# A change to a kernel

A Trainium2 kernel in Tile for eight cores. Each change is traced through the code before it is run; then its result is given, and at the end why.

## The inputs

From the reference program:

~~~python
kernel_name = 'mk_adj_preln_d2_adj_r2_da2dc6'
_drawn_inputs = setup_float32
def setup_float32(seed: int=0):
    np.random.seed(seed)
    _w = jnp.asarray
    def _rec_inputs():
        import jax
        import jax.numpy as jnp
        _gk = jax.random.key(0)
        x = -0.0002037 + 1 * jax.random.normal(jax.random.fold_in(_gk, 1), (5000, 128), jnp.float32)
        _a = jax.random.bernoulli(jax.random.fold_in(_gk, 2), 0.0004, (5000, 5000))
        _a = jnp.logical_or(_a, jnp.swapaxes(_a, -1, -2))
        _a = jnp.logical_or(_a, jnp.eye(5000, dtype=bool))
        _af = _a.astype(jnp.float32)
        adj = _af
        return (x, adj)
    x, adj = _rec_inputs()
    def _L0_gnn_setup():
        import jax, jax.numpy as jnp
        import numpy as np
        N = 5000
        F = 128
        C = 16
        AL = 0.1
        EPS = 1e-12
        key = jax.random.key(0)
        k1, k2, k3, k4 = jax.random.split(key, 4)
        A = (jax.random.uniform(k1, (N, N)) > 0.99).astype(jnp.float32)
        x = jax.random.normal(k2, (N, F), dtype=jnp.float32)
        h0 = jax.random.normal(k3, (N, F), dtype=jnp.float32)
        labels = jax.random.randint(k4, (N,), 0, C)
        y = jax.nn.one_hot(labels, C, dtype=jnp.float32)
        return {'input': x, 'A': A, 'h0': h0, 'y': y}
    _L0_gnn_all = _L0_gnn_setup()
    _L0_gnn_in = {k: v for k, v in _L0_gnn_all.items() if k in ('h0', 'y')}
    del _L0_gnn_all
    def _L1_gnn_setup():
        import jax, jax.numpy as jnp
        import numpy as np
        N = 5000
        NFEAT = 128
        NHID = 128
        key = jax.random.key(0)
        k1, k2, k3, k4 = jax.random.split(key, 4)
        x = jax.random.normal(k1, (N, NFEAT), dtype=jnp.float32)
        adj = jax.random.uniform(k2, (N, N), dtype=jnp.float32)
        stdv = 1.0 / np.sqrt(NHID)
        weight = jax.random.uniform(k3, (2 * NFEAT, NHID), dtype=jnp.float32, minval=-stdv, maxval=stdv)
        bias = jax.random.uniform(k4, (NHID,), dtype=jnp.float32, minval=-stdv, maxval=stdv)
        return {'x': x, 'adj': adj, 'weight': weight, 'bias': bias}
    _L1_gnn_all = _L1_gnn_setup()
    _L1_gnn_in = {k: v for k, v in _L1_gnn_all.items() if k in ('weight', 'bias')}
    del _L1_gnn_all
    return {'x': x, 'adj': adj, 'L0_gnn_h0': _L0_gnn_in['h0'], 'L0_gnn_y': _L0_gnn_in['y'], 'L1_gnn_weight': _L1_gnn_in['weight'], 'L1_gnn_bias': _L1_gnn_in['bias']}
def setup_float32(seed=0):
    import zlib
    import numpy as np
    out = dict(_drawn_inputs(seed))
    spreads = {}
    factors = {'L1_gnn_bias': 3.172}
    for name, (base, spread) in spreads.items():
        noise = np.random.default_rng([zlib.crc32(name.encode()), seed]).standard_normal(out[name].shape)
        drawn = base * np.exp(spread * noise) if base else spread * noise
        out[name] = jnp.asarray(drawn.astype(out[name].dtype))
    for name, factor in factors.items():
        out[name] = (out[name] * factor).astype(out[name].dtype)
    return out
def setup_inputs():
    return {k: jnp.asarray(v).astype(jnp.bfloat16) for k, v in setup_float32(0).items()}
~~~

## The kernel

This version passes the check below.

~~~python
import contextlib
from concourse import mybir, bass
from concourse.expressions import smin
BF = mybir.dt.bfloat16
F32 = mybir.dt.float32
U16 = mybir.dt.uint16
ALU = mybir.AluOpType
ACTF = mybir.ActivationFunctionType
ENG = mybir.EngineType
N = 5000
F = 128
P = 128
NB = 40
NC = 5
NG = NB * NC
GROUPS = [list(range(8))]
LAST = N - P
BATCH = 16
NJ = (NG + BATCH - 1) // BATCH
LOOK = 2
POOL_EV = 8
PAT = "R p f -> S p R f"
def input_shard_spec():
    return {}
def kernel(tc, ins, outs):
    nc = tc.nc
    x, adj, h0, y = ins["x"], ins["adj"], ins["L0_gnn_h0"], ins["L0_gnn_y"]
    w, bias = ins["L1_gnn_weight"], ins["L1_gnn_bias"]
    out = outs[0]
    with contextlib.ExitStack() as es:
        cp = es.enter_context(tc.sbuf_pool(name="const", bufs=1))
        wk = es.enter_context(tc.sbuf_pool(name="work", bufs=2))
        yyp = es.enter_context(tc.psum_pool(name="yyp", bufs=3))
        acp = es.enter_context(tc.psum_pool(name="acp", bufs=2))
        es.enter_context(tc.manual_schedule(engines={ENG.PE, ENG.Activation, ENG.DVE, ENG.Pool, ENG.SP}))
        ynat = cp.tile([P, NB, 16], BF, name="ynat")
        xT = cp.tile([P, NB * P], BF, name="xT")
        AT = cp.tile([P, NG, P], BF, name="AT")
        yown = cp.tile([P, NC, 16], BF, name="yown")
        x39 = cp.tile([P, F], BF, name="x39")
        apad = cp.tile([P, NC, P], BF, name="apad")
        xo = cp.tile([P, NC, F], BF, name="xo")
        ho = cp.tile([P, NC, F], BF, name="ho")
        wsb = cp.tile([P, 2, F], BF, name="wsb")
        bpad = cp.tile([P, F], BF, name="bpad")
        eps = cp.tile([P, 1], F32, name="eps")
        wz = cp.tile([P, 512], BF, name="wz")
        nc.vector.memset(wz[:], 0.0)
        nc.vector.memset(eps[:], 1e-5)
        nc.vector.memset(apad[:], 0.0)
        nc.vector.memset(bpad[:], 0.0)
        nc.scalar.dma_start(out=ynat[:, 0:39, :], in_=y[0:4992, :].rearrange("(b p) c -> p b c", p=P))
        nc.sync.dma_start_transpose(out=xT[:, 0:3072].unsqueeze(1), in_=x[0:3072, :])
        def rows(eng):
            pid = eng.partition_id()
            return eng.snap(pid * 640), eng.snap(smin(pid * 640 + 512, LAST))
        rs, rs4 = rows(nc.sync)
        nc.sync.dma_start_transpose(out=xT[:, 3072:4992].unsqueeze(1), in_=x[3072:4992, :])
        def load_at(t, b0, nb):
            if t == 4:
                src = adj[bass.ds(rs4, P), :]
            else:
                q, e = divmod(t, 2)
                src = adj[bass.ds(rs + 256 * q, 256), :].rearrange("(p two) c -> two p c", two=2)[e]
            nc.sync.dma_start_transpose(out=AT[:, NB * t + b0:NB * t + b0 + nb, :], in_=src[:, b0 * P:(b0 + nb) * P])
        load_at(0, 0, 16)
        load_at(0, 16, 23)
        load_at(1, 0, 39)
        load_at(2, 0, 39)
        load_at(3, 0, 39)
        load_at(4, 0, 24)
        load_at(4, 24, 15)
        warm = cp.tile([P, 1], F32, name="warm")
        nc.scalar.activation(out=warm[:], in_=eps[:], func=ACTF.Sqrt)
        ident = cp.tile([P, P], BF, name="ident")
        cmat = cp.tile([P, P], BF, name="cmat")
        nc.gpsimd.memset(ident[:], 0.0)
        nc.gpsimd.affine_select(out=ident[:], in_=ident[:], compare_op=ALU.not_equal, fill=1.0,
                                base=0, pattern=[[-1, P]], channel_multiplier=1)
        nc.gpsimd.memset(cmat[:], -1.0 / F)
        nc.gpsimd.affine_select(out=cmat[:], in_=cmat[:], compare_op=ALU.not_equal, fill=1.0 - 1.0 / F,
                                base=0, pattern=[[-1, P]], channel_multiplier=1)
        rp, rp4 = rows(nc.gpsimd)
        def load_own(dst, src):
            nc.gpsimd.dma_start(out=dst[:, 0:4, :].rearrange("p (q two) f -> p q (two f)", q=2),
                                in_=src[bass.ds(rp, 512), :].rearrange("(q p two) f -> p q (two f)", q=2, two=2))
            nc.gpsimd.dma_start(out=dst[:, 4, :], in_=src[bass.ds(rp4, P), :])
        load_own(yown, y)
        nc.gpsimd.dma_start(out=ynat[:, 39, :], in_=y[LAST:N, :])
        nc.gpsimd.dma_start(out=x39[:], in_=x[LAST:N, :])
        def load_late():
            for q in range(2):
                nc.gpsimd.dma_start(out=apad[:, 2 * q:2 * q + 2, 120:128],
                                    in_=adj[bass.ds(rp + 256 * q, 256), 4992:5000].rearrange("(p two) c -> p two c", two=2))
            nc.gpsimd.dma_start(out=apad[:, 4, 120:128], in_=adj[bass.ds(rp4, P), 4992:5000])
            load_own(xo, x)
            load_own(ho, h0)
            nc.gpsimd.dma_start(out=wsb[:], in_=w[:, :].rearrange("(k p) f -> p k f", p=P))
            nc.gpsimd.dma_start(out=bpad[0:1, :], in_=bias[:].rearrange("(o f) -> o f", o=1))
        invf = cp.tile([P, 1], BF, name="invf")
        nc.vector.memset(invf[:], 1.0 / F)
        ones = cp.tile([P, P], BF, name="ones")
        nc.vector.memset(ones[:], 1.0)
        ypad = cp.tile([P, 5, 4, 4, 32], BF, name="ypad")
        nc.vector.memset(ypad[:], 0.0)
        yopad = cp.tile([P, NC, 4, 32], BF, name="yopad")
        nc.vector.memset(yopad[:], 0.0)
        wt = yyp.tile([P, 8, P], F32, name="wt", tag="yy")
        for i in range(9):
            nc.tensor.matmul(wt[:, 0:4, :], lhsT=wz[:, 0:P], rhs=wz[:], start=True, stop=True)
        yT = cp.tile([P, 20, P], BF, name="yT")
        yoT = cp.tile([P, NC, P], BF, name="yoT")
        def emit_yprep():
            yn = ynat[:].rearrange("p (k h r) c -> p k h r c", h=2, r=4)
            for g in range(4):
                eng = nc.vector if g < 2 else nc.gpsimd
                eng.tensor_copy(out=ypad[:, :, :, g, 0:16], in_=yn[:, :, g % 2, :, :])
            nc.vector.tensor_copy(out=yopad[:, :, :, 0:16], in_=yown[:].unsqueeze(2).to_broadcast([P, NC, 4, 16]))
            tr0 = yyp.tile([P, 16, P], BF, name="tr0", tag="yy")
            tr1 = yyp.tile([P, 16, P], BF, name="tr1", tag="yy")
            for i in range(8):
                nc.tensor.transpose(tr0[:, i, :], ypad[:, i // 4, i % 4, :, :].rearrange("p g c -> p (g c)"), ident[:])
            for t in range(NC):
                nc.tensor.transpose(tr0[:, 8 + t, :], yopad[:, t, :, :].rearrange("p g c -> p (g c)"), ident[:])
            for i in range(8, 20):
                nc.tensor.transpose(tr1[:, i - 8, :], ypad[:, i // 4, i % 4, :, :].rearrange("p g c -> p (g c)"), ident[:])
            nc.vector.tensor_copy(out=yoT[:], in_=tr0[:, 8:13, :])
            nc.vector.tensor_copy(out=yT[:, 0:8, :], in_=tr0[:, 0:8, :])
            nc.vector.tensor_copy(out=yT[:, 8:20, :], in_=tr1[:, 0:12, :])
        ybs = {}
        def emit_yy(j):
            if j >= NJ:
                return
            n = min(BATCH, NG - BATCH * j)
            tiles = [yyp.tile([P, 8, P], F32, name="yy", tag="yy") for _ in range(n // 8)]
            for r in range(4):
                for g in range(n // 4):
                    G = BATCH * j + 4 * g + r
                    t, b = divmod(G, NB)
                    k = b // 8
                    nc.tensor.matmul(tiles[g // 2][:, 4 * (g % 2) + r, :], lhsT=yT[32 * g:32 * g + 32, 4 * k + r, :],
                                     rhs=yoT[32 * g:32 * g + 32, t, :], start=True, stop=True)
            yb = wk.tile([P, BATCH, P], BF, name="yb", bufs=LOOK + 3)
            nc.scalar.copy(out=yb[:, 0:8, :], in_=tiles[0][:])
            if n > 8:
                e = 8 if j < 4 else POOL_EV
                nc.scalar.copy(out=yb[:, 8:8 + e, :], in_=tiles[1][:, 0:e, :])
                if e < 8:
                    nc.gpsimd.tensor_copy(out=yb[:, 8 + e:16, :], in_=tiles[1][:, e:8, :])
            ybs[j] = yb
        sqT = cp.tile([P, NB * P], BF, name="sqT")
        uall = cp.tile([P, NB, F], BF, name="uall")
        hall = cp.tile([P, NB, F], BF, name="hall")
        rstd = cp.tile([P, NB], F32, name="rstd")
        spss = {}
        def emit_sums(i, b0, b1):
            if b0 not in spss:
                spss[b0] = acp.tile([P, 2, NB], F32, name="sps", tag="acc")
            src = (xT, sqT)[i]
            for b in range(b0, b1):
                nc.tensor.matmul(spss[b0][:, i, b - b0:b - b0 + 1], lhsT=src[:, b * P:(b + 1) * P], rhs=invf[:],
                                 start=True, stop=True)
        def emit_sq(b0, b1):
            nc.vector.tensor_tensor(out=sqT[:, b0 * P:b1 * P], in0=xT[:, b0 * P:b1 * P], in1=xT[:, b0 * P:b1 * P],
                                    op=ALU.mult)
        def emit_rstd(b0, b1):
            n = b1 - b0
            sps = spss[b0]
            st = wk.tile([P, NB], F32, name="st")
            nc.vector.tensor_copy(out=st[:, 0:n], in_=sps[:, 0, 0:n])
            var = wk.tile([P, NB], F32, name="var")
            nc.vector.tensor_tensor(out=var[:, 0:n], in0=st[:, 0:n], in1=st[:, 0:n], op=ALU.mult)
            nc.vector.tensor_tensor(out=var[:, 0:n], in0=sps[:, 1, 0:n], in1=var[:, 0:n], op=ALU.subtract)
            nc.vector.tensor_scalar(out=var[:, 0:n], in0=var[:, 0:n], scalar1=0.0, scalar2=None, op0=ALU.max)
            std = wk.tile([P, NB], F32, name="std")
            nc.scalar.activation(out=std[:, 0:n], in_=var[:, 0:n], func=ACTF.Sqrt, bias=eps[:])
            nc.vector.reciprocal(out=rstd[:, b0:b1], in_=std[:, 0:n])
        def emit_center(k):
            cps = yyp.tile([P, 8, F], F32, name="cps", tag="yy")
            for r in range(8):
                nc.tensor.matmul(cps[:, r, :], lhsT=xT[:, (k + r) * P:(k + r + 1) * P], rhs=cmat[:], start=True, stop=True)
            nc.scalar.activation(out=uall[:, k:k + 8, :], in_=cps[:], func=ACTF.Relu)
        def emit_scale(eng, k):
            eng.tensor_tensor(out=hall[:, k:k + 8, :], in0=uall[:, k:k + 8, :],
                              in1=rstd[:, k:k + 8].unsqueeze(2).to_broadcast([P, 8, F]), op=ALU.mult)
        emit_sq(0, 24)
        for k in (0, 8, 16):
            emit_center(k)
        emit_sums(0, 0, 24)
        emit_sums(1, 0, 24)
        emit_yprep()
        load_late()
        emit_rstd(0, 24)
        emit_yy(0)
        for k in (0, 8, 16):
            emit_scale(nc.gpsimd, k)
        pa = acp.tile([P, NC + 1, P], BF, name="pa", tag="acc")
        nc.tensor.transpose(pa[:, NC, :], x39[:], ident[:])
        nc.vector.tensor_copy(out=xT[:, 4992:5120], in_=pa[:, NC, :])
        emit_sq(24, 40)
        emit_center(24)
        emit_center(32)
        emit_sums(0, 24, 40)
        emit_sums(1, 24, 40)
        emit_rstd(24, 40)
        emit_yy(1)
        emit_scale(nc.gpsimd, 24)
        emit_scale(nc.gpsimd, 32)
        xb = cp.tile([P, NC, F], F32, name="xb")
        x1 = cp.tile([P, NC, F], F32, name="x1")
        uTA = [cp.tile([P, 2 * P], BF, name=f"uT{q}") for q in range(2)]
        uTB = cp.tile([P, P], BF, name="uTB")
        gA = cp.tile([P, 4, F], BF, name="gA")
        gB = cp.tile([P, F], BF, name="gB")
        accs = {}
        Ws = {}
        def split(j):
            n = min(BATCH, NG - BATCH * j)
            return n, (n if j < 3 or j > 10 else 9)
        def emit_mult_pool(j):
            if j >= NJ:
                return
            n, d = split(j)
            W = wk.tile([P, BATCH, P], BF, name="W", bufs=4)
            Ws[j] = W
            if d < n:
                G = BATCH * j
                nc.gpsimd.tensor_tensor(out=W[:, d:n, :], in0=ybs[j][:, d:n, :], in1=AT[:, G + d:G + n, :], op=ALU.mult)
        def emit_mult(j):
            n, d = split(j)
            W = Ws.pop(j)
            WA = wk.tile([P, BATCH, P], BF, name="WA", bufs=3)
            yb = ybs.pop(j)
            G = BATCH * j
            nc.vector.tensor_tensor(out=W[:, 0:d, :], in0=yb[:, 0:d, :], in1=AT[:, G:G + d, :], op=ALU.mult)
            nc.vector.tensor_single_scalar(out=WA[:, 0:n, :].bitcast(U16), in_=W[:, 0:n, :].bitcast(U16), scalar=0x7FFF,
                                           op=ALU.bitwise_and)
            return W, WA
        def emit_wh(j, W, WA):
            n = min(BATCH, NG - BATCH * j)
            for r in range(n):
                t, b = divmod(BATCH * j + r, NB)
                if b == 0:
                    accs[t] = acp.tile([P, 512], F32, name="acc", tag="acc")
                acc = accs[t]
                nc.tensor.matmul(acc[:, 0:F], lhsT=W[:, r, :], rhs=hall[:, b, :], start=(b == 0), stop=(b == NB - 1),
                                 skip_group_check=True)
                nc.tensor.matmul(acc[:, F:F + 1], lhsT=WA[:, r, :], rhs=ones[:, 0:1], start=False, stop=(b == NB - 1),
                                 skip_group_check=True)
        mvs = {}
        us = {}
        def emit_x1(t):
            acc = accs[t]
            l1 = wk.tile([P, 1], F32, name="l1")
            nc.vector.tensor_scalar(out=l1[:], in0=acc[:, F:F + 1], scalar1=1e-12, scalar2=1.0 / 0.9, op0=ALU.max, op1=ALU.mult)
            rl = wk.tile([P, 1], F32, name="rl")
            nc.vector.reciprocal(out=rl[:], in_=l1[:])
            nc.vector.scalar_tensor_tensor(out=x1[:, t, :], in0=acc[:, 0:F], scalar=rl[:], in1=xb[:, t, :],
                                           op0=ALU.mult, op1=ALU.add)
            bs = wk.tile([P, 6], F32, name="bs")
            nc.vector.bn_stats(out=bs[:], in_=x1[:, t, :])
            mv = wk.tile([P, 2], F32, name="mv")
            nc.vector.bn_aggr(out=mv[:], in_=bs[:])
            sd = wk.tile([P, 1], F32, name="sd")
            nc.scalar.activation(out=sd[:], in_=mv[:, 1:2], func=ACTF.Sqrt, bias=eps[:])
            mvs[t] = (mv, sd)
        def emit_u(t):
            mv, sd = mvs.pop(t)
            rd = wk.tile([P, 1], F32, name="rd")
            nc.vector.reciprocal(out=rd[:], in_=sd[:])
            u = wk.tile([P, F], BF, name="u")
            nc.vector.tensor_scalar(out=u[:], in0=x1[:, t, :], scalar1=mv[:, 0:1], scalar2=rd[:], op0=ALU.subtract, op1=ALU.mult)
            us[t] = u
        def emit_uT(t):
            u = us.pop(t)
            ups = accs[t][:, 192:256].bitcast(BF)
            nc.tensor.transpose(ups, u[:], ident[:])
            if t < 4:
                q, e = divmod(t, 2)
                dst = uTA[q][:].rearrange("k (p two) -> k two p", two=2)[:, e, :]
            else:
                dst = uTB[:]
            nc.scalar.activation(out=dst, in_=ups, func=ACTF.Relu)
        def emit_g(t):
            gps = accs[t][:, 256:512]
            if t == 4:
                nc.tensor.matmul(gps[:, 0:F], lhsT=uTB[:], rhs=wsb[:, 1, :], start=True, stop=True)
                nc.vector.tensor_copy(out=gB[:], in_=gps[:, 0:F])
            else:
                q = t // 2
                for e in range(2):
                    nc.tensor.matmul(gps[:, e * F:(e + 1) * F], lhsT=uTA[q][:, e * P:(e + 1) * P], rhs=wsb[:, 1, :],
                                     start=True, stop=True)
                nc.scalar.copy(out=gA[:, 2 * q:2 * q + 2, :].rearrange("p e f -> p (e f)"), in_=gps)
        endj = [(NB * t + NB - 1) // BATCH for t in range(NC)]
        prev = None
        emit_mult_pool(0)
        for j in range(NJ + 1):
            for t in (1, 3):
                if j == endj[t] + 4:
                    emit_g(t)
            emit_yy(j + LOOK)
            for t in range(4):
                if j == endj[t] + 3:
                    emit_u(t)
            emit_mult_pool(j + 1)
            ww = emit_mult(j) if j < NJ else None
            if j == 1:
                for t in range(NC):
                    nc.tensor.transpose(pa[:, t, :], apad[:, t, :], ident[:])
                nc.vector.tensor_copy(out=AT[:].rearrange("p (t b) i -> p t b i", t=NC)[:, :, 39, :], in_=pa[:, 0:NC, :])
                nc.vector.scalar_tensor_tensor(out=xb[:], in0=ho[:], scalar=0.1, in1=xo[:], op0=ALU.mult, op1=ALU.add)
            for t in range(4):
                if j == endj[t] + 2:
                    emit_x1(t)
            if prev is not None:
                emit_wh(j - 1, *prev)
            for t in range(4):
                if j == endj[t] + 3:
                    emit_uT(t)
            prev = ww
        emit_x1(4)
        gallA = cp.tile([P, 8, 4 * F], BF, name="gallA")
        gallB = cp.tile([P, 8, F], BF, name="gallB")
        fin = [cp.tile([P, 2, F], BF, name=f"fin{q}") for q in range(3)]
        oall = [cp.tile([P, 8, 2 * F], BF, name=f"oall{q}") for q in range(2)] + [cp.tile([P, 8, F], BF, name="oall2")]
        shared = [gallA[:], gallB[:], oall[0][:], oall[1][:], oall[2][:]]
        with tc.collective(replica_groups=GROUPS, shared_outs=shared, sems=5) as cc:
            sem = cc.sems
            cc.remote_dma_broadcast_einops(gallA[:], gA[:].rearrange("p t f -> p (t f)"), remote_sem=sem[0], repeat=PAT)
            emit_u(4)
            emit_uT(4)
            emit_g(4)
            cc.remote_dma_broadcast_einops(gallB[:], gB[:], remote_sem=sem[1], repeat=PAT)
            cc.wait_inc(sem[0], 16, acquire=[gallA[:]])
            cc.wait_inc(sem[1], 16, acquire=[gallB[:]])
            ac2 = [yyp.tile([P, 2, 512], F32, name="ac2", tag="yy") for _ in range(3)]
            def a2(t):
                q, e = divmod(t, 2)
                return ac2[q][:, e, 0:F]
            for t in range(NC):
                nc.tensor.matmul(a2(t), lhsT=ones[:], rhs=bpad[:], start=True, stop=False)
                if t < 4:
                    q, e = divmod(t, 2)
                    ust = uTA[q][:].rearrange("k (p two) -> k two p", two=2)[:, e, :]
                else:
                    ust = uTB[:]
                nc.tensor.matmul(a2(t), lhsT=ust, rhs=wsb[:, 0, :], start=False, stop=False)
            def bulk(t):
                for c in range(8):
                    for k in range(4):
                        nc.tensor.matmul(a2(t), lhsT=AT[:, NB * t + 5 * c + k, :], rhs=gallA[:, c, k * F:(k + 1) * F],
                                         start=False, stop=False)
            def rest(t):
                for c in range(8):
                    nc.tensor.matmul(a2(t), lhsT=AT[:, NB * t + 5 * c + 4, :], rhs=gallB[:, c, :], start=False, stop=(c == 7))
            def finish(t):
                q, e = divmod(t, 2)
                nc.vector.scalar_tensor_tensor(out=fin[q][:, e, :], in0=a2(t), scalar=0.0, in1=x1[:, t, :],
                                               op0=ALU.max, op1=ALU.add)
            def send(q):
                src = fin[q][:].rearrange("p e f -> p (e f)") if q < 2 else fin[2][:, 0, :]
                cc.remote_dma_broadcast_einops(oall[q][:], src, remote_sem=sem[2 + q], repeat=PAT)
            bulk(0)
            bulk(1)
            rest(0)
            finish(0)
            rest(1)
            finish(1)
            send(0)
            for t in range(2, NC):
                bulk(t)
                rest(t)
                finish(t)
                if t == 3:
                    send(1)
            send(2)
            for q in range(3):
                cc.wait_inc(sem[2 + q], 16, acquire=[oall[q][:]])
        o = out[0:4480, :].rearrange("(c r) f -> r c f", r=640)
        for q in range(2):
            nc.sync.dma_start(out=o[256 * q:256 * q + 256].rearrange("(p two) c f -> p c two f", two=2),
                              in_=oall[q][:, 0:7, :].rearrange("p c (two f) -> p c two f", two=2))
            nc.scalar.dma_start(out=out[4480 + 256 * q:4736 + 256 * q, :].rearrange("(p two) f -> p two f", two=2),
                                in_=oall[q][:, 7, :].rearrange("p (two f) -> p two f", two=2))
        nc.sync.dma_start(out=o[512:640].rearrange("p c f -> p c f"), in_=oall[2][:, 0:7, :])
        nc.scalar.dma_start(out=out[4992:5000, :], in_=oall[2][120:128, 7, :])
~~~

## The check

Each version is built for the chip and then run in the instruction-level simulator with its race detector on. The run must end, and the outputs must be finite and agree with the reference within bounds. A version can fail by a data race, a semaphore race, a deadlock, NaN or inf, wrong values, a read of memory that it has not written, or a refusal by the build. The simulator fills memory that was never written with NaN and refuses most reads of bytes that still belong to an earlier tile. Tile gives a tile its slot at its first write; tiles of one tag take their slots in the order in which the code first writes them, while other ready work may be reordered; a deadlock over slots is found when the kernel is built.

## Change 1, to the kernel above

~~~diff
--- before.py
+++ after.py
@@ -18,7 +18,6 @@
 BATCH = 16
 NJ = (NG + BATCH - 1) // BATCH
 LOOK = 2
-POOL_EV = 8
 PAT = "R p f -> S p R f"
 def input_shard_spec():
     return {}
@@ -88,11 +87,11 @@
         load_own(yown, y)
         nc.gpsimd.dma_start(out=ynat[:, 39, :], in_=y[LAST:N, :])
         nc.gpsimd.dma_start(out=x39[:], in_=x[LAST:N, :])
+        for q in range(2):
+            nc.gpsimd.dma_start(out=apad[:, 2 * q:2 * q + 2, 120:128],
+                                in_=adj[bass.ds(rp + 256 * q, 256), 4992:5000].rearrange("(p two) c -> p two c", two=2))
+        nc.gpsimd.dma_start(out=apad[:, 4, 120:128], in_=adj[bass.ds(rp4, P), 4992:5000])
         def load_late():
-            for q in range(2):
-                nc.gpsimd.dma_start(out=apad[:, 2 * q:2 * q + 2, 120:128],
-                                    in_=adj[bass.ds(rp + 256 * q, 256), 4992:5000].rearrange("(p two) c -> p two c", two=2))
-            nc.gpsimd.dma_start(out=apad[:, 4, 120:128], in_=adj[bass.ds(rp4, P), 4992:5000])
             load_own(xo, x)
             load_own(ho, h0)
             nc.gpsimd.dma_start(out=wsb[:], in_=w[:, :].rearrange("(k p) f -> p k f", p=P))
@@ -124,12 +123,16 @@
                 nc.tensor.transpose(tr0[:, 8 + t, :], yopad[:, t, :, :].rearrange("p g c -> p (g c)"), ident[:])
             for i in range(8, 20):
                 nc.tensor.transpose(tr1[:, i - 8, :], ypad[:, i // 4, i % 4, :, :].rearrange("p g c -> p (g c)"), ident[:])
+            return tr0, tr1
+        def emit_yT(tr0, tr1):
             nc.vector.tensor_copy(out=yoT[:], in_=tr0[:, 8:13, :])
             nc.vector.tensor_copy(out=yT[:, 0:8, :], in_=tr0[:, 0:8, :])
             nc.vector.tensor_copy(out=yT[:, 8:20, :], in_=tr1[:, 0:12, :])
         ybs = {}
-        def emit_yy(j):
+        def emit_yy(j, mid=()):
             if j >= NJ:
+                for f in mid:
+                    f()
                 return
             n = min(BATCH, NG - BATCH * j)
             tiles = [yyp.tile([P, 8, P], F32, name="yy", tag="yy") for _ in range(n // 8)]
@@ -142,11 +145,10 @@
                                      rhs=yoT[32 * g:32 * g + 32, t, :], start=True, stop=True)
             yb = wk.tile([P, BATCH, P], BF, name="yb", bufs=LOOK + 3)
             nc.scalar.copy(out=yb[:, 0:8, :], in_=tiles[0][:])
+            for f in mid:
+                f()
             if n > 8:
-                e = 8 if j < 4 else POOL_EV
-                nc.scalar.copy(out=yb[:, 8:8 + e, :], in_=tiles[1][:, 0:e, :])
-                if e < 8:
-                    nc.gpsimd.tensor_copy(out=yb[:, 8 + e:16, :], in_=tiles[1][:, e:8, :])
+                nc.scalar.copy(out=yb[:, 8:16, :], in_=tiles[1][:])
             ybs[j] = yb
         sqT = cp.tile([P, NB * P], BF, name="sqT")
         uall = cp.tile([P, NB, F], BF, name="uall")
@@ -188,22 +190,26 @@
             emit_center(k)
         emit_sums(0, 0, 24)
         emit_sums(1, 0, 24)
-        emit_yprep()
-        load_late()
+        trs = emit_yprep()
         emit_rstd(0, 24)
-        emit_yy(0)
+        emit_yT(*trs)
         for k in (0, 8, 16):
             emit_scale(nc.gpsimd, k)
+        emit_yy(0)
         pa = acp.tile([P, NC + 1, P], BF, name="pa", tag="acc")
         nc.tensor.transpose(pa[:, NC, :], x39[:], ident[:])
+        for t in range(NC):
+            nc.tensor.transpose(pa[:, t, :], apad[:, t, :], ident[:])
         nc.vector.tensor_copy(out=xT[:, 4992:5120], in_=pa[:, NC, :])
+        nc.vector.tensor_copy(out=AT[:].rearrange("p (t b) i -> p t b i", t=NC)[:, :, 39, :], in_=pa[:, 0:NC, :])
         emit_sq(24, 40)
+        emit_yy(1)
+        emit_sums(0, 24, 40)
+        emit_sums(1, 24, 40)
         emit_center(24)
         emit_center(32)
-        emit_sums(0, 24, 40)
-        emit_sums(1, 24, 40)
         emit_rstd(24, 40)
-        emit_yy(1)
+        load_late()
         emit_scale(nc.gpsimd, 24)
         emit_scale(nc.gpsimd, 32)
         xb = cp.tile([P, NC, F], F32, name="xb")
@@ -213,32 +219,33 @@
         gA = cp.tile([P, 4, F], BF, name="gA")
         gB = cp.tile([P, F], BF, name="gB")
         accs = {}
-        Ws = {}
+        Ws, WAs = {}, {}
         def split(j):
             n = min(BATCH, NG - BATCH * j)
-            return n, (n if j < 3 or j > 10 else 9)
+            return n, (n if j < 3 or j > 10 else 10)
         def emit_mult_pool(j):
             if j >= NJ:
                 return
             n, d = split(j)
-            W = wk.tile([P, BATCH, P], BF, name="W", bufs=4)
+            W = wk.tile([P, BATCH, P], BF, name="W", bufs=5)
             Ws[j] = W
             if d < n:
                 G = BATCH * j
                 nc.gpsimd.tensor_tensor(out=W[:, d:n, :], in0=ybs[j][:, d:n, :], in1=AT[:, G + d:G + n, :], op=ALU.mult)
         def emit_mult(j):
             n, d = split(j)
-            W = Ws.pop(j)
+            G = BATCH * j
+            nc.vector.tensor_tensor(out=Ws[j][:, 0:d, :], in0=ybs.pop(j)[:, 0:d, :], in1=AT[:, G:G + d, :], op=ALU.mult)
+        def emit_abs(j):
+            n, d = split(j)
             WA = wk.tile([P, BATCH, P], BF, name="WA", bufs=3)
-            yb = ybs.pop(j)
-            G = BATCH * j
-            nc.vector.tensor_tensor(out=W[:, 0:d, :], in0=yb[:, 0:d, :], in1=AT[:, G:G + d, :], op=ALU.mult)
-            nc.vector.tensor_single_scalar(out=WA[:, 0:n, :].bitcast(U16), in_=W[:, 0:n, :].bitcast(U16), scalar=0x7FFF,
+            nc.vector.tensor_single_scalar(out=WA[:, 0:n, :].bitcast(U16), in_=Ws[j][:, 0:n, :].bitcast(U16), scalar=0x7FFF,
                                            op=ALU.bitwise_and)
-            return W, WA
-        def emit_wh(j, W, WA):
+            WAs[j] = WA
+        def emit_wh(j, r0=0, r1=BATCH):
             n = min(BATCH, NG - BATCH * j)
-            for r in range(n):
+            W, WA = Ws[j], WAs[j]
+            for r in range(r0, min(r1, n)):
                 t, b = divmod(BATCH * j + r, NB)
                 if b == 0:
                     accs[t] = acp.tile([P, 512], F32, name="acc", tag="acc")
@@ -247,8 +254,7 @@
                                  skip_group_check=True)
                 nc.tensor.matmul(acc[:, F:F + 1], lhsT=WA[:, r, :], rhs=ones[:, 0:1], start=False, stop=(b == NB - 1),
                                  skip_group_check=True)
-        mvs = {}
-        us = {}
+        l1s, bss, mvs, sds, us = {}, {}, {}, {}, {}
         def emit_x1(t):
             acc = accs[t]
             l1 = wk.tile([P, 1], F32, name="l1")
@@ -257,69 +263,81 @@
             nc.vector.reciprocal(out=rl[:], in_=l1[:])
             nc.vector.scalar_tensor_tensor(out=x1[:, t, :], in0=acc[:, 0:F], scalar=rl[:], in1=xb[:, t, :],
                                            op0=ALU.mult, op1=ALU.add)
+        def emit_bn(t):
             bs = wk.tile([P, 6], F32, name="bs")
             nc.vector.bn_stats(out=bs[:], in_=x1[:, t, :])
             mv = wk.tile([P, 2], F32, name="mv")
             nc.vector.bn_aggr(out=mv[:], in_=bs[:])
+            mvs[t] = mv
+        def emit_sqrt(t):
             sd = wk.tile([P, 1], F32, name="sd")
-            nc.scalar.activation(out=sd[:], in_=mv[:, 1:2], func=ACTF.Sqrt, bias=eps[:])
-            mvs[t] = (mv, sd)
+            nc.scalar.activation(out=sd[:], in_=mvs[t][:, 1:2], func=ACTF.Sqrt, bias=eps[:])
+            sds[t] = sd
         def emit_u(t):
-            mv, sd = mvs.pop(t)
             rd = wk.tile([P, 1], F32, name="rd")
-            nc.vector.reciprocal(out=rd[:], in_=sd[:])
+            nc.vector.reciprocal(out=rd[:], in_=sds[t][:])
             u = wk.tile([P, F], BF, name="u")
-            nc.vector.tensor_scalar(out=u[:], in0=x1[:, t, :], scalar1=mv[:, 0:1], scalar2=rd[:], op0=ALU.subtract, op1=ALU.mult)
+            nc.vector.tensor_scalar(out=u[:], in0=x1[:, t, :], scalar1=mvs[t][:, 0:1], scalar2=rd[:], op0=ALU.subtract,
+                                    op1=ALU.mult)
             us[t] = u
         def emit_uT(t):
-            u = us.pop(t)
-            ups = accs[t][:, 192:256].bitcast(BF)
-            nc.tensor.transpose(ups, u[:], ident[:])
+            nc.tensor.transpose(accs[t][:, 192:256].bitcast(BF), us[t][:], ident[:])
+        def emit_relu(t):
             if t < 4:
                 q, e = divmod(t, 2)
                 dst = uTA[q][:].rearrange("k (p two) -> k two p", two=2)[:, e, :]
             else:
                 dst = uTB[:]
-            nc.scalar.activation(out=dst, in_=ups, func=ACTF.Relu)
-        def emit_g(t):
-            gps = accs[t][:, 256:512]
-            if t == 4:
-                nc.tensor.matmul(gps[:, 0:F], lhsT=uTB[:], rhs=wsb[:, 1, :], start=True, stop=True)
-                nc.vector.tensor_copy(out=gB[:], in_=gps[:, 0:F])
+            nc.vector.tensor_scalar(out=dst, in0=accs[t][:, 192:256].bitcast(BF), scalar1=0.0, scalar2=None, op0=ALU.max)
+        def emit_g(q):
+            gps = yyp.tile([P, 2, F], F32, name="gps", tag="yy")
+            if q == 2:
+                nc.tensor.matmul(gps[:, 0, :], lhsT=uTB[:], rhs=wsb[:, 1, :], start=True, stop=True)
+                nc.scalar.copy(out=gB[:], in_=gps[:, 0, :])
             else:
-                q = t // 2
                 for e in range(2):
-                    nc.tensor.matmul(gps[:, e * F:(e + 1) * F], lhsT=uTA[q][:, e * P:(e + 1) * P], rhs=wsb[:, 1, :],
+                    nc.tensor.matmul(gps[:, e, :], lhsT=uTA[q][:, e * P:(e + 1) * P], rhs=wsb[:, 1, :],
                                      start=True, stop=True)
-                nc.scalar.copy(out=gA[:, 2 * q:2 * q + 2, :].rearrange("p e f -> p (e f)"), in_=gps)
-        endj = [(NB * t + NB - 1) // BATCH for t in range(NC)]
-        prev = None
+                nc.scalar.copy(out=gA[:, 2 * q:2 * q + 2, :], in_=gps[:])
+        plan = {}
+        for t in range(4):
+            e = (NB * t + NB - 1) // BATCH
+            if t % 2 == 0:
+                links = [("B", 2, emit_x1), ("A", 3, emit_bn), ("S", 3, emit_sqrt), ("B", 3, emit_u), ("T", 3, emit_uT),
+                         ("A", 4, emit_relu)]
+            else:
+                links = [("A", 3, emit_x1), ("B", 3, emit_bn), ("S", 4, emit_sqrt), ("A", 4, emit_u), ("P", 4, emit_uT),
+                         ("B", 4, emit_relu)]
+            for slot, off, f in links:
+                plan.setdefault((slot, e + off), []).append((f, t))
+        def run(slot, j):
+            for f, t in plan.get((slot, j), []):
+                f(t)
         emit_mult_pool(0)
         for j in range(NJ + 1):
-            for t in (1, 3):
-                if j == endj[t] + 4:
-                    emit_g(t)
-            emit_yy(j + LOOK)
-            for t in range(4):
-                if j == endj[t] + 3:
-                    emit_u(t)
             emit_mult_pool(j + 1)
-            ww = emit_mult(j) if j < NJ else None
+            early = any(f is emit_bn for f, t in plan.get(("A", j), []))
+            if not early:
+                emit_yy(j + LOOK, mid=[lambda: run("S", j)])
+            if j < NJ:
+                emit_mult(j)
             if j == 1:
-                for t in range(NC):
-                    nc.tensor.transpose(pa[:, t, :], apad[:, t, :], ident[:])
-                nc.vector.tensor_copy(out=AT[:].rearrange("p (t b) i -> p t b i", t=NC)[:, :, 39, :], in_=pa[:, 0:NC, :])
                 nc.vector.scalar_tensor_tensor(out=xb[:], in0=ho[:], scalar=0.1, in1=xo[:], op0=ALU.mult, op1=ALU.add)
-            for t in range(4):
-                if j == endj[t] + 2:
-                    emit_x1(t)
-            if prev is not None:
-                emit_wh(j - 1, *prev)
-            for t in range(4):
-                if j == endj[t] + 3:
-                    emit_uT(t)
-            prev = ww
+            run("A", j)
+            if early:
+                emit_yy(j + LOOK, mid=[lambda: run("S", j)])
+            if j > 0:
+                emit_abs(j - 1)
+            run("P", j)
+            run("B", j)
+            if j > 0:
+                emit_wh(j - 1)
+            run("T", j)
+            if j == NJ - 1:
+                emit_g(0)
         emit_x1(4)
+        emit_bn(4)
+        emit_g(1)
         gallA = cp.tile([P, 8, 4 * F], BF, name="gallA")
         gallB = cp.tile([P, 8, F], BF, name="gallB")
         fin = [cp.tile([P, 2, F], BF, name=f"fin{q}") for q in range(3)]
@@ -328,9 +346,11 @@
         with tc.collective(replica_groups=GROUPS, shared_outs=shared, sems=5) as cc:
             sem = cc.sems
             cc.remote_dma_broadcast_einops(gallA[:], gA[:].rearrange("p t f -> p (t f)"), remote_sem=sem[0], repeat=PAT)
+            emit_sqrt(4)
             emit_u(4)
             emit_uT(4)
-            emit_g(4)
+            emit_relu(4)
+            emit_g(2)
             cc.remote_dma_broadcast_einops(gallB[:], gB[:], remote_sem=sem[1], repeat=PAT)
             cc.wait_inc(sem[0], 16, acquire=[gallA[:]])
             cc.wait_inc(sem[1], 16, acquire=[gallB[:]])
~~~

### Trace

1. Hunks in order.
 - `POOL_EV` goes.
 - The `apad` loads move ahead of `load_late` on the Pool queue.
 - `emit_yprep` returns `tr0, tr1`; the copies to `yoT`/`yT` become `emit_yT`.
 - `emit_yy` takes `mid`; its second copy is always `yb[:, 8:16, :]`.
 - The preamble is reordered: rstd before `emit_yT`, `pa` transposes of `apad` and the AT block 39 copy early, `emit_yy(1)` before the centers, `load_late()` late.
 - `W` gets 5 slots; the pool share starts at 10; `emit_abs` is split off.
 - `emit_x1` splits into x1, bn, sqrt; relu moves to DVE; `gps` moves from the acc bank to tag `yy`.
 - A `plan` table drives the loop. The tail uses `emit_sqrt(4)`, `emit_relu(4)`, `emit_g(2)`.

2. Does dropping `POOL_EV` alter data? It was 8, so `e` was always 8 and the Pool branch never ran. `yb[:, 8:16, :]` from `tiles[1][:]` is the same copy. No other use of the name remains in the printed code.

3. Preamble slots of `yy` (3 slots of 4 KiB, 2 banks each). First writes: wt s0, cps0 s1, cps8 s2, cps16 s0, tr0 s1, tr1 s2, yy0a s0, yy0b s1. Can yy0b starve? It needs the `tr0` copies in `emit_yT`, which sit on DVE behind `emit_rstd(0, 24)`. That needs the sums (earlier on PE) and a Sqrt on ACT, which follows the relus of cps 0, 8, 16 and precedes the yy0 copies. Nothing there waits on yy0.

4. Next: yy1a s2 (tr1 read), yy1b s0 after the first yy0 ACT copy, cps24 s1 after the second, cps32 s2 after yy1a's copy. ACT order is yy0 copies, yy1 copies, relu 24, relu 32, Sqrt, which is the order PE needs. `emit_center` now comes after both sums; the sums need only `xT`, `sqT`, `invf` and an acc slot. No cycle.

5. Tag `acc`, 2 slots of one bank: sps(0) s0, pa s1, sps(24) s0, acc0 s1, acc1 s0. sps(24) needs the reads in `emit_rstd(0, 24)`, issued earlier on DVE. acc0 is first written in `emit_wh(0)` at j=1; pa's last read is now in the preamble. `pa` is 6·128·2 = 1536 B, one bank. Its six bf16 transposes do not accumulate, so the bit clearing the Trainium skill's PSUM page describes harms nothing.

6. Who writes `apad` before its transposes? The DVE memset, then the three Pool DMAs, all emitted before `pa[:, t, :]`. `AT[...][:, :, 39, :]` holds G = 39, 79, 119, 159, 199; the loads fill b 0..38 only, so no load overwrites it. First reader is batch 2, later in the code. Block 39 of `xT` is copied before `emit_sq(24, 40)`, the sums and `emit_center(32)`.

7. `load_late` now follows `emit_rstd(24, 40)`. First readers: `xb` at j=1 (xo, ho), `emit_g(0)` at j=12 (wsb), the tail (bpad). All are later, and its DMAs wait on nothing produced by the loop.

8. `W` lifetimes. `split` gives j=3..10 d=10 of n=16, and j=12 n=d=8. At j=2 Pool writes `W3[10:16]` from `ybs[3]`, made at j=1, before DVE writes `W2`. First-write order is W0, W1, W3, W2, W4, W5; W5 takes W0's slot, freed by `emit_wh(0)` at j=1. `emit_abs(j-1)` reads 0:n after both halves exist. Batch 3 at trip 4: DVE wrote 0:10 at trip 3 and Pool 10:16 at trip 2. `WA` has 3 slots; in code order one is live at a time. `yb` is popped in `emit_mult(j)`, after the pool half used it at j-1.

9. Space: one more `W` slot is 4096 B. Const tiles come to about 142.9 KB; yb 20480 + W 20480 + WA 12288 = 53248 B; small tiles add a few KB. About 198 KB against about 208 KiB leaves over 10 KB.

10. Plan, with e = 2, 4, 7, 9.
 - t0: x1 B4, bn A5, S5, u B5, uT T5, relu A6.
 - t1: x1 A7, bn B7, S8, u A8, uT P8, relu B8.
 - t2: B9, A10, S10, B10, T10, A11.
 - t3: A12, B12, S13, A13, P13, B13.
 Is S emitted before bn at j=5 or 10? `early` finds `emit_bn` in slot A, so `emit_yy` with `mid` follows `run("A", j)`. At j=8 and 13 bn came a trip before. At j=13 `emit_yy(15)` takes the `j >= NJ` branch, which runs `mid` before returning, so `sds[3]` exists for u.

11. Is each acc finished before x1? acc0 ends in batch 2, `emit_wh(2)` at j=3, x1 at 4. acc1: wh(4) at j=5, x1 at 7. acc2: wh(7) at 8, x1 at 9. acc3: wh(9) at 10, x1 at 12. acc4: wh(12) at 13, x1 after the loop.

12. Acc slot reuse is the likely deadlock. acc2 starts at G=80, batch 5, wh(5) at j=6; relu(0) at A6 precedes it. acc3 starts at G=120, batch 7, wh(7) at j=8, and needs relu(1) at B8. DVE reaches relu after mult(8), u(1), abs(7). u(1) needs the Sqrt inside `emit_yy(10)`, behind PE matmuls issued before P8. uT(1) is on PE at P8, ahead of wh(7). So PE waits only on DVE work whose inputs precede it. acc4 starts at G=160, batch 10, wh(10) at j=11; relu(2) at A11 comes first.

13. Does uT damage a sum? It writes bf16 over columns 192:256 of the finished acc, whose bank holds no other group; the open acc is in the other bank. x1's DVE read of 0:129 is before it and Tile orders the pair. relu on DVE reads bf16 PSUM and writes bf16 SBUF, which the PSUM page allows.

14. `gps` is [P, 2, F] fp32, 1 KiB of a 2-bank slot. `emit_g(0)` at j=12 follows relu(0) and relu(1); `emit_g(1)` after the loop follows relu(2) A11 and relu(3) B13. Two single-matmul groups in one bank never accumulate. For q=2 only `gps[:, 0, :]` is written and read. All three are freed by ACT copies before `ac2` takes its three slots.

15. Small tiles at 2 slots: mv lives A5–B5, B7–A8, A10–B10, B12–A13, then t=4; never more than two. `gA` is fully written before the first broadcast, and `gB` before the second; semaphores and waits are unchanged.

16. Nothing traced reaches a failure. The riskiest new dependence is acc3 taking acc1's slot in trip 8; it closes because `run("P", j)` and `run("B", j)` stand before `emit_wh(j - 1)`. A pass is forecast.

Verdict before the run: it passes the check (chance of passing: 90 in 100).

### Result

The version passed the check.

## Why change 1 passed

A near version read memory that it had not written, or went out of bounds:

~~~text
concourse.bass_interp.WorkerFailure: Worker process crashed during simulation: 1 (exit code 1), 2 (exit code 1), 3 (exit code 1), 4 (exit code 1), 5 (exit code 1), 6 (exit code 1), 7 (exit code 1), 8 (exit code 1)
Worker 1 raised RuntimeError: Attempt to read data for psum tensor acc_620 (id: 25) accessed memory that's uninitialized
(The other workers' errors are in this exception's `raised`, and on stderr.)
~~~

From that version to this one:

~~~diff
--- before.py
+++ after.py
@@ -329,6 +329,6 @@
             if j > 0:
                 emit_abs(j - 1)
+            run("P", j)
             run("B", j)
-            run("P", j)
             if j > 0:
                 emit_wh(j - 1)
~~~

For odd row tiles the plan puts the transpose and its reader in one trip: `("P", 4, emit_uT(t))` and `("B", 4, emit_relu)` for t=1 and t=3. `emit_uT` writes `accs[t][:, 192:256]`; `emit_relu` reads those columns. The acc matmuls write only columns 0 to 128, so nothing else fills them.

What keeps it right is `run("P", j)` standing before `run("B", j)`. The schedule is manual, and the dependency is taken from the code's order: a reader emitted first has no earlier write to wait for.

The near version has the two lines swapped. At j=8 `emit_relu(1)` is then emitted before `emit_uT(1)` and reads PSUM that no instruction has written. Its message says so: "Attempt to read data for psum tensor acc_620" that is "uninitialized". Likely the tensor is `accs[1]`, whose pair comes first; the message names only the tensor. The plan's even tiles, t=0 and t=2, are safe in both versions: uT runs in "T" of trip e+3, relu in "A" of trip e+4. The rule comes from the code and the message.

On a chip. No chip run of this version is shown, and a pass in the simulator leaves that open.

The trace in hindsight. The forecast was right. Step 12 decided it: it runs trip 8 as mult(8), u(1), abs(7), uT(1), relu(1), and step 16 names `run("P", j)` and `run("B", j)` before `emit_wh(j - 1)`. It treats the pair as a slot question, though, and never says that P must precede B because relu(1) reads what uT(1) writes.

The lives of mv in step 15 agree with the plan in step 10. Step 9's "Const tiles come to about 142.9 KB" is given without the sum, but it holds: the const tiles add up to 142922 B per partition, with `gallA`, `gallB`, `fin` and `oall` included.

The pass settles the doubts over slots and space.

To carry over. When a change spreads a producer and its reader over named slots of a software pipeline, check for each pair planned in the same trip that the producer's slot is emitted before the reader's.
